# A change to a kernel

A Trainium2 kernel in Tile for eight cores. Each change is traced through the code before it is run; then its result is given, and at the end why.

## The inputs

From the reference program:

~~~python
kernel_name = 'mk_seq_postln_d1_jaxref_r4_e8e2b7'
~~~

The reference program's inputs, by name, type and shape, before any split over the cores:

~~~text
L0_attn_x: bfloat16 [8, 512, 256]
L0_attn_Wk: bfloat16 [256, 256]
L0_attn_Wq: bfloat16 [256, 256]
L0_attn_Wv: bfloat16 [256, 256]
L0_attn_Wo: bfloat16 [256, 256]
L0_attn_bo: bfloat16 [256]
L0_attn_kln_g: bfloat16 [16]
L0_attn_kln_b: bfloat16 [16]
L0_attn_qln_g: bfloat16 [16]
L0_attn_qln_b: bfloat16 [16]
L0_ffn_router_w: bfloat16 [8, 256]
L0_ffn_router_b: bfloat16 [8]
L0_ffn_temperature: bfloat16 [1]
L0_ffn_wg: bfloat16 [8, 256, 512]
L0_ffn_wp: bfloat16 [8, 256, 512]
L0_ffn_wo: bfloat16 [8, 512, 256]
~~~

## The kernel

This version passes the check below.

~~~python
import concourse.bass as bass
import concourse.tile as tile
from concourse import mybir
F32 = mybir.dt.float32
BF = mybir.dt.bfloat16
I32 = mybir.dt.int32
ALU = mybir.AluOpType
ACTF = mybir.ActivationFunctionType
AX = mybir.AxisListType
EPS = 1e-5
def input_shard_spec():
    return {"L0_attn_x": (("core_a", "core_b", "hbm"), None, None)}
def kernel(tc, ins, outs):
    nc = tc.nc
    out = outs[0]
    x_d = ins["L0_attn_x"]
    with (
        tc.sbuf_pool(name="const", bufs=1) as cp,
        tc.sbuf_pool(name="wts", bufs=1) as wp_,
        tc.sbuf_pool(name="act", bufs=1) as ap_,
        tc.sbuf_pool(name="work", bufs=3) as wk,
        tc.psum_pool(name="ps_s", bufs=2) as ps_s,
        tc.psum_pool(name="ps_a", bufs=1) as ps_a,
        tc.psum_pool(name="ps_m", bufs=1) as ps_m,
        tc.psum_pool(name="ps_o", bufs=2) as ps_o,
        tc.manual_schedule(engines={mybir.EngineType.PE, mybir.EngineType.DVE, mybir.EngineType.Activation, mybir.EngineType.Pool}),
    ):
        nc.scalar.preload_act_table_set("natural_log_exp_and_others")
        x_tok = ap_.tile([128, 4, 256], BF, name="x_tok")
        Wsb = {n: wp_.tile([128, 2, 256], BF, name=f"sb_{n}") for n in ("Wk", "Wq", "Wv", "Wo")}
        def load_w(eng, n):
            eng.dma_start(out=Wsb[n][:], in_=ins["L0_attn_" + n].rearrange("(b p) e -> p b e", p=128))
        p4 = cp.tile([16, 4], BF, name="p4")
        def load_p(eng, i):
            n = ("qln_g", "qln_b", "kln_g", "kln_b")[i]
            eng.dma_start(out=p4[:, i:i + 1], in_=ins["L0_attn_" + n].rearrange("(d o) -> d o", o=1))
        for hf in range(2):
            nc.sync.dma_start(out=x_tok[:, 2 * hf:2 * hf + 2], in_=x_d[0, 256 * hf:256 * hf + 256].rearrange("(b p) e -> p b e", p=128))
        load_w(nc.scalar, "Wk")
        load_w(nc.scalar, "Wq")
        load_p(nc.sync, 0)
        load_p(nc.sync, 1)
        load_p(nc.scalar, 2)
        load_p(nc.scalar, 3)
        load_w(nc.sync, "Wv")
        load_w(nc.sync, "Wo")
        rwb = cp.tile([8, 256], BF, name="rwb")
        nc.sync.dma_start(out=rwb[:], in_=ins["L0_ffn_router_w"][:, :])
        bo_b = cp.tile([128, 256], BF, name="bo_b")
        nc.sync.dma_start(out=bo_b[:], in_=ins["L0_attn_bo"][:].partition_broadcast(128))
        rb_b = cp.tile([128, 8], BF, name="rb_b")
        nc.sync.dma_start(out=rb_b[:], in_=ins["L0_ffn_router_b"][:].partition_broadcast(128))
        tmp_b = cp.tile([128, 1], BF, name="tmp_b")
        nc.sync.dma_start(out=tmp_b[:], in_=ins["L0_ffn_temperature"][:].partition_broadcast(128))
        wg = [wp_.tile([128, 2, 2, 512], BF, name=f"wg{h}") for h in range(4)]
        wpj = [wp_.tile([128, 2, 2, 512], BF, name=f"wpj{h}") for h in range(4)]
        wo = [wp_.tile([128, 2, 4, 256], BF, name=f"wo{h}") for h in range(4)]
        for h in range(4):
            e = slice(2 * h, 2 * h + 2)
            nc.sync.dma_start(out=wg[h][:], in_=ins["L0_ffn_wg"][e].rearrange("e (k p) f -> p e k f", p=128))
        for h in range(4):
            e = slice(2 * h, 2 * h + 2)
            nc.sync.dma_start(out=wpj[h][:], in_=ins["L0_ffn_wp"][e].rearrange("e (k p) f -> p e k f", p=128))
            nc.sync.dma_start(out=wo[h][:], in_=ins["L0_ffn_wo"][e].rearrange("e (k p) f -> p e k f", p=128))
        warm = cp.tile([128, 512], BF, name="warm")
        nc.vector.memset(warm[:], 0.0)
        ident = cp.tile([128, 128], BF, name="ident")
        nc.vector.memset(ident[:], 0.0)
        blk = cp.tile([128, 8, 16], BF, name="blk")
        nc.vector.memset(blk[:], 1.0 / 16)
        nc.gpsimd.affine_select(out=ident[:], in_=ident[:], compare_op=ALU.not_equal, fill=1.0, base=0, pattern=[[-1, 128]], channel_multiplier=1)
        nc.gpsimd.affine_select(out=blk[:], in_=blk[:], compare_op=ALU.is_ge, fill=0.0, base=0, pattern=[[-16, 8], [0, 16]], channel_multiplier=1)
        nc.gpsimd.affine_select(out=blk[:], in_=blk[:], compare_op=ALU.is_ge, fill=0.0, base=15, pattern=[[16, 8], [0, 16]], channel_multiplier=-1)
        blk2 = blk[:].rearrange("p a b -> p (a b)")
        epsc = cp.tile([128, 1], F32, name="epsc")
        nc.vector.memset(epsc[:], EPS)
        mhalf = cp.tile([128, 1], F32, name="mhalf")
        nc.vector.memset(mhalf[:], -0.5)
        va = ap_.tile([128, 4, 16, 17], BF, name="va")
        nc.vector.memset(va[:, :, :, 16:17], 1.0)
        onesf = cp.tile([128, 128], F32, name="onesf")
        nc.vector.memset(onesf[:], 1.0)
        e0 = cp.tile([128, 128], BF, name="e0")
        nc.vector.memset(e0[:], 0.0)
        nc.vector.memset(e0[0:1, :], 1.0)
        cen = cp.tile([128, 128], BF, name="cen")
        nc.vector.tensor_tensor(out=cen[:], in0=ident[:], in1=blk2, op=ALU.subtract)
        r16 = cp.tile([16, 8, 16], BF, name="r16")
        nc.vector.tensor_copy(r16[:], ident[0:16, 0:16].unsqueeze(1).to_broadcast([16, 8, 16]))
        identf = cp.tile([128, 128], F32, name="identf")
        nc.gpsimd.tensor_copy(identf[:], ident[:])
        aTs = ap_.tile([128, 2, 512], BF, name="aTs")
        nc.gpsimd.memset(aTs[:], 0.0)
        xT = ap_.tile([128, 2, 512], BF, name="xT")
        WT = {n: wp_.tile([128, 2, 256], BF, name=f"T_{n}") for n in Wsb}
        pwarm = ps_o.tile([128, 512], F32, name="pwarm", tag="o")
        for _ in range(5):
            nc.tensor.matmul(pwarm[:], lhsT=warm[:, 0:128], rhs=warm[:], start=True, stop=True, skip_group_check=True)
        def xT_part(k):
            pt = ps_a.tile([128, 512], BF, name="pt", tag="a")
            for b in range(4):
                nc.tensor.transpose(pt[:, b * 128:(b + 1) * 128], x_tok[:, b, k * 128:(k + 1) * 128], ident[:])
            (nc.scalar.copy if k else nc.vector.tensor_copy)(xT[:, k, :], pt[:])
        def wT_cen(n):
            pw = ps_m.tile([128, 512], F32, name="pw", tag="m")
            for k in range(2):
                for fb in range(2):
                    nc.tensor.matmul(pw[:, k * 256 + fb * 128:k * 256 + fb * 128 + 128], lhsT=Wsb[n][:, fb, k * 128:(k + 1) * 128], rhs=cen[:], start=True, stop=True, skip_group_check=True)
            return pw
        def wT_plain(n, cp_eng):
            pw = ps_m.tile([128, 512], BF, name="pwb", tag="m")
            for k in range(2):
                for fb in range(2):
                    nc.tensor.transpose(pw[:, k * 256 + fb * 128:k * 256 + fb * 128 + 128], Wsb[n][:, fb, k * 128:(k + 1) * 128], ident[:])
            cp_eng(WT[n][:].rearrange("p k f -> p (k f)"), pw[:])
        kT = [ap_.tile([128, 512], BF, name=f"kT{c}") for c in range(2)]
        qm = [ap_.tile([128, 4, 8, 128], BF, name=f"qm{c}") for c in range(2)]
        nt = {}
        def qk_mm(n, c, pq):
            for k in range(2):
                nc.tensor.matmul(pq, lhsT=WT[n][:, k, c * 128:(c + 1) * 128], rhs=xT[:, k, :], start=(k == 0), stop=(k == 1))
            sq = wk.tile([128, 512], BF, name="sq")
            nc.scalar.activation(sq[:], pq, ACTF.Square)
            nt[n, c] = [pq, sq]
        def qk_var(n, c, pv):
            nc.tensor.matmul(pv, lhsT=blk2, rhs=nt[n, c][1][:], start=True, stop=True)
            rs = wk.tile([128, 512], F32, name="rs")
            nc.scalar.activation(rs[:], pv, ACTF.Ln, bias=epsc[:])
            nc.scalar.activation(rs[:], rs[:], ACTF.Exp, scale=-0.5)
            nt[n, c].append(rs)
        def qk_mul(n, c):
            pq, _, rs = nt[n, c]
            qn = wk.tile([128, 512], BF, name="qn")
            nc.vector.tensor_tensor(out=qn[:], in0=pq, in1=rs[:], op=ALU.mult)
            nt[n, c].append(qn)
        def k_fin(c):
            nc.vector.tensor_scalar(out=kT[c][:], in0=nt["Wk", c][3][:], scalar1=gb[:, 2:3], scalar2=gb[:, 3:4], op0=ALU.mult, op1=ALU.add)
        def q_fin(c, heads, eng):
            qv = nt["Wq", c][3][:].rearrange("p (b i) -> p b i", b=4)
            for a in heads:
                eng.tensor_scalar(out=qm[c][:, :, a, :], in0=qv, scalar1=sc[:, a:a + 1], scalar2=bs[:, a:a + 1], op0=ALU.mult, op1=ALU.add)
        def v_part(h):
            pv = ps_s.tile([128, 2, 512], F32, name="pv", tag="s")
            for i in range(2):
                b = 2 * h + i
                for k in range(2):
                    nc.tensor.matmul(pv[:, i, 0:256], lhsT=xT[:, k, b * 128:(b + 1) * 128], rhs=WT["Wv"][:, k, :], start=(k == 0), stop=(k == 1))
            nc.scalar.copy(va[:, 2 * h:2 * h + 2, :, 0:16], pv[:, :, 0:256].rearrange("p b (h d) -> p b h d", d=16))
        gb = cp.tile([128, 4], F32, name="gb")
        sc = cp.tile([128, 8], F32, name="sc")
        bs = cp.tile([128, 8], F32, name="bs")
        pw = wT_cen("Wk")
        nc.vector.tensor_copy(WT["Wk"][:, 0, :], pw[:, 0:256])
        nc.scalar.copy(WT["Wk"][:, 1, :], pw[:, 256:512])
        xT_part(0)
        xT_part(1)
        pw = wT_cen("Wq")
        nc.vector.tensor_copy(WT["Wq"][:, 0, :], pw[:, 0:256])
        nc.scalar.copy(WT["Wq"][:, 1, :], pw[:, 256:512])
        pgb4 = ps_a.tile([128, 4], F32, name="pgb4", tag="a")
        nc.tensor.matmul(pgb4[:], lhsT=r16[:].rearrange("p a d -> p (a d)"), rhs=p4[:], start=True, stop=True)
        pk0 = ps_s.tile([128, 2, 512], F32, name="pk0", tag="s")
        pq0 = ps_s.tile([128, 2, 512], F32, name="pq0", tag="s")
        qk_mm("Wk", 0, pk0[:, 0])
        qk_mm("Wq", 0, pq0[:, 0])
        nc.vector.tensor_copy(gb[:], pgb4[:])
        nc.vector.tensor_scalar(out=sc[:], in0=blk[:, :, 0], scalar1=gb[:, 0:1], scalar2=None, op0=ALU.mult)
        nc.vector.tensor_scalar(out=bs[:], in0=blk[:, :, 0], scalar1=gb[:, 1:2], scalar2=None, op0=ALU.mult)
        qk_var("Wk", 0, pk0[:, 1])
        pk1 = ps_o.tile([128, 512], F32, name="pk1", tag="o")
        qk_mm("Wk", 1, pk1[:])
        qk_var("Wq", 0, pq0[:, 1])
        pq1 = ps_a.tile([128, 512], F32, name="pq1", tag="a")
        qk_mm("Wq", 1, pq1[:])
        wT_plain("Wv", nc.vector.tensor_copy)
        qk_mul("Wk", 0)
        k_fin(0)
        qk_mul("Wq", 0)
        q_fin(0, (2, 3, 7), nc.gpsimd)
        q_fin(0, (0, 1), nc.vector)
        pkv = ps_o.tile([128, 512], F32, name="pkv", tag="o")
        qk_var("Wk", 1, pkv[:])
        v_part(0)
        q_fin(0, (4, 5, 6), nc.vector)
        qk_mul("Wk", 1)
        pqv = ps_m.tile([128, 512], F32, name="pqv", tag="m")
        qk_var("Wq", 1, pqv[:])
        v_part(1)
        k_fin(1)
        qk_mul("Wq", 1)
        q_fin(1, (2, 3, 7), nc.gpsimd)
        q_fin(1, (0, 1, 4, 5, 6), nc.vector)
        wT_plain("Wo", nc.vector.tensor_copy)
        rwf = cp.tile([8, 256], F32, name="rwf")
        nc.gpsimd.tensor_copy(rwf[:], rwb[:])
        rwT = cp.tile([128, 2, 8], F32, name="rwT")
        itemp = cp.tile([128, 1], F32, name="itemp")
        nitemp = cp.tile([128, 1], F32, name="nitemp")
        rbt = cp.tile([128, 8], F32, name="rbt")
        srw = cp.tile([128, 8], F32, name="srw")
        def router_setup():
            prw = ps_a.tile([128, 2, 8], F32, name="prw", tag="a")
            for k in range(2):
                nc.tensor.transpose(prw[:, k, :], rwf[:, k * 128:(k + 1) * 128], identf[0:8, 0:8])
            nc.vector.tensor_copy(rwT[:], prw[:])
            psr = ps_a.tile([128, 8], F32, name="psr", tag="a")
            for k in range(2):
                nc.tensor.matmul(psr[:], lhsT=onesf[:], rhs=rwT[:, k, :], start=(k == 0), stop=(k == 1))
            nc.vector.tensor_copy(srw[:], psr[:])
            nc.vector.tensor_scalar(out=itemp[:], in0=tmp_b[:], scalar1=0.1, scalar2=None, op0=ALU.max)
            nc.vector.reciprocal(itemp[:], itemp[:])
            nc.vector.tensor_scalar(out=nitemp[:], in0=itemp[:], scalar1=-1.0, scalar2=None, op0=ALU.mult)
            nc.vector.tensor_scalar(out=rbt[:], in0=rb_b[:], scalar1=itemp[:], scalar2=None, op0=ALU.mult)
        x1 = ap_.tile([128, 4, 256], F32, name="x1")
        x1b = ap_.tile([128, 4, 256], BF, name="x1b")
        x1T = ap_.tile([128, 2, 512], BF, name="x1T")
        la = ap_.tile([128, 4, 8], F32, name="la")
        cm = ap_.tile([8, 4], F32, name="cm")
        IBS = (2, 0, 1, 3)
        banks = [(ib, cg, j) for ib in IBS for cg in range(4) for j in range(ib + 1)]
        units = [banks[i:i + 2] for i in range(0, len(banks), 2)]
        last_unit = {}
        for u, un in enumerate(units):
            for ib, cg, j in un:
                last_unit[ib, cg] = u
        Pt = {}
        def do_S(u):
            st = ps_s.tile([128, 2, 512], F32, name="st", tag="s")
            P = wk.tile([128, 2, 512], BF, name="P", tag="P", bufs=6)
            for i, (ib, cg, j) in enumerate(units[u]):
                c, hg = cg // 2, cg % 2
                nc.tensor.matmul(st[:, i, :], lhsT=kT[c][:, j * 128:(j + 1) * 128], rhs=qm[c][:, ib, 4 * hg:4 * hg + 4, :], start=True, stop=True)
            nc.scalar.activation(P[:], st[:], ACTF.Exp)
            for i, (ib, cg, j) in enumerate(units[u]):
                if j == ib:
                    pv = P[:, i, :].rearrange("p (h i) -> p h i", i=128)
                    nc.gpsimd.affine_select(out=pv, in_=pv, compare_op=ALU.is_ge, fill=0.0, base=0, pattern=[[0, 4], [1, 128]], channel_multiplier=-1)
                Pt[ib, cg, j] = P[:, i, :]
        po = {}
        def do_AV(ib, cg):
            if cg == 0:
                po[ib] = ps_o.tile([128, 16, 17], F32, name="po", tag="o")
            for a in range(4):
                h = 4 * cg + a
                for j in range(ib + 1):
                    nc.tensor.matmul(po[ib][:, h, :], lhsT=Pt[ib, cg, j][:, a * 128:(a + 1) * 128], rhs=va[:, j, h, :], start=(j == 0), stop=(j == ib), skip_group_check=True)
        ch = {}
        def ch0(ib):
            rc = wk.tile([128, 16], F32, name="rc")
            nc.vector.reciprocal(rc[:], po[ib][:, :, 16])
            at = wk.tile([128, 16, 16], BF, name="at")
            nc.vector.tensor_tensor(out=at[:], in0=po[ib][:, :, 0:16], in1=rc[:].unsqueeze(2).to_broadcast([128, 16, 16]), op=ALU.mult)
            ch[ib, "at"] = at
        def ch1(ib):
            cs = slice(ib * 128, ib * 128 + 128)
            py = ps_a.tile([128, 512], F32, name="py", tag="a")
            ch[ib, "py"] = py
            nc.tensor.matmul(py[:, 0:256], lhsT=ident[:], rhs=x_tok[:, ib, :], start=True, stop=False, skip_group_check=True)
            nc.tensor.matmul(py[:, 0:256], lhsT=ident[:], rhs=bo_b[:], start=False, stop=False, skip_group_check=True)
            for k in range(2):
                nc.tensor.matmul(py[:, 256 + k * 128:384 + k * 128], lhsT=ident[:], rhs=xT[:, k, cs], start=False, stop=False, skip_group_check=True)
                nc.tensor.matmul(py[:, 256 + k * 128:384 + k * 128], lhsT=bo_b[:, k * 128:(k + 1) * 128], rhs=e0[:], start=False, stop=False, skip_group_check=True)
            atv = ch[ib, "at"][:].rearrange("p h d -> p (h d)")
            pt = ps_m.tile([128, 2, 128], BF, name="ptt", tag="m")
            for k in range(2):
                nc.tensor.transpose(pt[:, k, :], atv[:, k * 128:(k + 1) * 128], ident[:])
            aT = wk.tile([128, 2, 128], BF, name="aT")
            nc.vector.tensor_tensor(out=aT[:], in0=pt[:], in1=aTs[:, :, cs], op=ALU.add)
            ch[ib, "aT"] = aT
        def ch2(ib):
            py, aT = ch[ib, "py"], ch[ib, "aT"]
            for k in range(2):
                for f in range(2):
                    nc.tensor.matmul(py[:, 256 + k * 128:384 + k * 128], lhsT=WT["Wo"][:, f, k * 128:(k + 1) * 128], rhs=aT[:, f, :], start=False, stop=(f == 1), skip_group_check=True)
            for f in range(2):
                nc.tensor.matmul(py[:, 0:256], lhsT=aT[:, f, :], rhs=WT["Wo"][:, f, :], start=False, stop=(f == 1), skip_group_check=True)
            yT = wk.tile([128, 2, 128], F32, name="yT", bufs=2)
            nc.scalar.copy(yT[:].rearrange("p k t -> p (k t)"), py[:, 256:512])
            ch[ib, "yT"] = yT
            st = wk.tile([128, 6], F32, name="bnst")
            nc.vector.bn_stats(out=st[:], in_=py[:, 0:256])
            mv = wk.tile([128, 2], F32, name="bnmv")
            nc.vector.bn_aggr(out=mv[:], in_=st[:])
            rs = wk.tile([128, 1], F32, name="bnrs")
            nc.vector.tensor_tensor(out=rs[:], in0=mv[:, 1:2], in1=epsc[:], op=ALU.add)
            nc.gpsimd.tensor_tensor(out=rs[:], in0=rs[:], in1=mhalf[:], op=ALU.pow)
            ch[ib, "mv"], ch[ib, "rs"] = mv, rs
        def ch3(ib):
            mv, rs, yT = ch[ib, "mv"], ch[ib, "rs"], ch[ib, "yT"]
            pr = ps_m.tile([128, 8], F32, name="pr", tag="m")
            for k in range(2):
                nc.tensor.matmul(pr[:], lhsT=yT[:, k, :], rhs=rwT[:, k, :], start=(k == 0), stop=(k == 1))
            nc.vector.tensor_scalar(out=x1[:, ib, :], in0=ch[ib, "py"][:, 0:256], scalar1=mv[:, 0:1], scalar2=rs[:], op0=ALU.subtract, op1=ALU.mult)
            nc.gpsimd.tensor_copy(x1b[:, ib, :], x1[:, ib, :])
            s0 = wk.tile([128, 8], F32, name="s0")
            nc.vector.scalar_tensor_tensor(out=s0[:], in0=srw[:], scalar=mv[:, 0:1], in1=pr[:], op0=ALU.mult, op1=ALU.subtract)
            nrs = wk.tile([128, 1], F32, name="nrs")
            nc.vector.tensor_tensor(out=nrs[:], in0=rs[:], in1=nitemp[:], op=ALU.mult)
            s1 = wk.tile([128, 8], F32, name="s1")
            nc.vector.scalar_tensor_tensor(out=s1[:], in0=s0[:], scalar=nrs[:], in1=rbt[:], op0=ALU.mult, op1=ALU.add)
            mx = wk.tile([128, 1], F32, name="mx")
            nc.vector.tensor_reduce(out=mx[:], in_=s1[:], axis=AX.X, op=ALU.max, negate=True)
            ch[ib, "s1"], ch[ib, "mx"] = s1, mx
        def ch4(ib):
            cs = slice(ib * 128, ib * 128 + 128)
            ex = wk.tile([128, 8], F32, name="ex")
            es = wk.tile([128, 1], F32, name="es")
            nc.scalar.activation(ex[:], ch[ib, "s1"][:], ACTF.Exp, bias=ch[ib, "mx"][:], accum_out=es[:])
            nc.scalar.activation(es[:], es[:], ACTF.Ln)
            ch[ib, "es"] = es
            pt = ps_a.tile([128, 2, 128], BF, name="px1", tag="a")
            for k in range(2):
                nc.tensor.transpose(pt[:, k, :], x1b[:, ib, k * 128:(k + 1) * 128], ident[:])
            nc.vector.tensor_copy(x1T[:, :, cs], pt[:])
        def ch5(ib):
            nc.vector.tensor_scalar(out=la[:, ib, :], in0=ch[ib, "s1"][:], scalar1=ch[ib, "mx"][:], scalar2=ch[ib, "es"][:], op0=ALU.add, op1=ALU.subtract)
        def ch6(ib):
            pl = ps_m.tile([8, 128], F32, name="pl", tag="m")
            nc.tensor.transpose(pl[:], la[:, ib, :], identf[:])
            nc.vector.tensor_reduce(out=cm[:, ib:ib + 1], in_=pl[:], axis=AX.X, op=ALU.max)
        rg = [ap_.tile([128, 8, 4, 128], BF, name=f"rg{b}") for b in range(4)]
        gq = []
        def g_mm(dst, b, e):
            for f in range(4):
                for k in range(2):
                    nc.tensor.matmul(dst[:, f * 128:(f + 1) * 128], lhsT=wg[e // 2][:, e % 2, k, f * 128:(f + 1) * 128], rhs=x1T[:, k, b * 128:b * 128 + 128], start=(k == 0), stop=(k == 1), skip_group_check=True)
        def g_one(b, e):
            pg = ps_m.tile([128, 512], F32, name="pg", tag="m")
            g_mm(pg, b, e)
            nc.vector.tensor_scalar(out=rg[b][:, e].rearrange("p f t -> p (f t)"), in0=pg[:], scalar1=0.0, scalar2=None, op0=ALU.max)
        def g_two(b, e):
            pg = ps_s.tile([128, 2, 512], F32, name="pg2", tag="s")
            g_mm(pg[:, 0], b, e)
            g_mm(pg[:, 1], b, e + 1)
            nc.scalar.activation(rg[b][:, e:e + 2].rearrange("p e f t -> p e (f t)"), pg[:], ACTF.Relu)
        def fill(n):
            for _ in range(n):
                if not gq:
                    return
                b, e = gq.pop(0)
                if late[0] and e % 2 == 0:
                    gq.pop(0)
                    g_two(b, e)
                else:
                    g_one(b, e)
        late = [False]
        A = wk.tile([128, 4, 8], F32, name="A")
        G = wk.tile([128, 4, 8], BF, name="G")
        def row_sum():
            r = wk.tile([128, 4], F32, name="rsum")
            nc.vector.tensor_reduce(out=r[:], in_=A[:], axis=AX.X, op=ALU.add)
            return r
        def row_scale(r):
            nc.vector.reciprocal(r[:], r[:])
            nc.vector.tensor_tensor(out=A[:], in0=A[:], in1=r[:].unsqueeze(2).to_broadcast([128, 4, 8]), op=ALU.mult)
        def sink0():
            cmx = wk.tile([8, 1], F32, name="cmx")
            nc.vector.tensor_reduce(out=cmx[:], in_=cm[:], axis=AX.X, op=ALU.max)
            cmb = wk.tile([8, 128], F32, name="cmb")
            nc.vector.tensor_copy(cmb[:], cmx[:].to_broadcast([8, 128]))
            pc = ps_a.tile([128, 8], F32, name="pc", tag="a")
            nc.tensor.matmul(pc[:], lhsT=cmb[:], rhs=identf[0:8, 0:8], start=True, stop=True)
            nc.vector.tensor_tensor(out=la[:], in0=la[:], in1=pc[:].unsqueeze(1).to_broadcast([128, 4, 8]), op=ALU.subtract)
            nc.scalar.activation(A[:], la[:], ACTF.Exp)
        def sink_it(it):
            if it > 0:
                row_scale(row_sum())
            pcs = ps_a.tile([128, 8], F32, name="pcs", tag="a")
            for b in range(4):
                nc.tensor.matmul(pcs[:], lhsT=onesf[:], rhs=A[:, b, :], start=(b == 0), stop=(b == 3))
            rcs = wk.tile([128, 8], F32, name="rcs")
            nc.vector.reciprocal(rcs[:], pcs[:])
            nc.vector.tensor_tensor(out=A[:], in0=A[:], in1=rcs[:].unsqueeze(1).to_broadcast([128, 4, 8]), op=ALU.mult)
        def sink_end():
            r = row_sum()
            nc.vector.tensor_scalar(out=r[:], in0=r[:], scalar1=1e-8, scalar2=None, op0=ALU.add)
            row_scale(r)
            v8 = wk.tile([128, 4, 8], F32, name="v8")
            rep = wk.tile([128, 4, 8], F32, name="rep")
            vs = wk.tile([128, 4], F32, name="vs")
            for b in range(4):
                nc.vector.max(out=v8[:, b, :], in_=A[:, b, :])
            nc.vector.tensor_tensor(out=vs[:], in0=v8[:, :, 0], in1=v8[:, :, 1], op=ALU.add)
            nc.vector.tensor_scalar(out=vs[:], in0=vs[:], scalar1=1e-8, scalar2=None, op0=ALU.add)
            nc.vector.reciprocal(vs[:], vs[:])
            nc.vector.memset(v8[:, :, 2:8], -7.0)
            for b in range(4):
                nc.vector.match_replace(out=rep[:, b, :], in_to_replace=v8[:, b, :], in_values=A[:, b, :], imm_value=-1.0)
            nc.vector.tensor_scalar(out=rep[:], in0=rep[:], scalar1=0.0, scalar2=None, op0=ALU.is_lt)
            nc.vector.tensor_tensor(out=A[:], in0=A[:], in1=rep[:], op=ALU.mult)
            nc.vector.tensor_tensor(out=G[:], in0=A[:], in1=vs[:].unsqueeze(2).to_broadcast([128, 4, 8]), op=ALU.mult)
        xg = ap_.tile([128, 8, 2, 512], BF, name="xg")
        def gate_x(e):
            pgb = ps_a.tile([128, 512], F32, name="pgb", tag="a")
            for b in range(4):
                nc.tensor.matmul(pgb[:, b * 128:(b + 1) * 128], lhsT=G[:, b, e:e + 1].to_broadcast([128, 128]), rhs=ident[:], start=True, stop=True, skip_group_check=True)
            gbs = wk.tile([128, 512], BF, name="gbs", bufs=2)
            nc.scalar.copy(gbs[:], pgb[:])
            nc.vector.tensor_tensor(out=xg[:, e], in0=x1T[:], in1=gbs[:].unsqueeze(1).to_broadcast([128, 2, 512]), op=ALU.mult)
        hs = {}
        def p_two(b, e):
            pp = ps_s.tile([128, 2, 512], F32, name="pp", tag="s")
            for i in range(2):
                for f in range(4):
                    for k in range(2):
                        nc.tensor.matmul(pp[:, i, f * 128:(f + 1) * 128], lhsT=wpj[e // 2][:, i, k, f * 128:(f + 1) * 128], rhs=xg[:, e + i, k, b * 128:b * 128 + 128], start=(k == 0), stop=(k == 1), skip_group_check=True)
            h = wk.tile([128, 2, 4, 128], BF, name="h")
            nc.vector.tensor_tensor(out=h[:].rearrange("p e f t -> p e (f t)"), in0=rg[b][:, e:e + 2].rearrange("p e f t -> p e (f t)"), in1=pp[:], op=ALU.mult)
            hs[b, e] = h
        acc = {}
        fin = [ap_.tile([128, 256], BF, name=f"fin{b}") for b in range(4)]
        every = [ap_.tile([128, 8, 256], BF, name=f"every{b}") for b in range(4)]
        def down_two(b, e):
            if e == 0:
                acc[b] = ps_o.tile([128, 256], F32, name="acc", tag="o")
            for i in range(2):
                for f in range(4):
                    nc.tensor.matmul(acc[b][:], lhsT=hs[b, e][:, i, f, :], rhs=wo[e // 2][:, i, f, :], start=(e + i == 0 and f == 0), stop=(e + i == 7 and f == 3), skip_group_check=True)
        with tc.collective(replica_groups=[list(range(8))], shared_outs=[t[:] for t in every], sems=4) as cc:
            def finish_block(b):
                y = wk.tile([128, 256], F32, name="y2")
                nc.vector.scalar_tensor_tensor(out=y[:], in0=x1[:, b, :], scalar=2.0, in1=acc[b][:], op0=ALU.mult, op1=ALU.add)
                layernorm(nc, wk, y, fin[b][:], epsc, mhalf)
                cc.remote_dma_broadcast_einops(every[b][:], fin[b][:], remote_sem=cc.sems[b], repeat="R p f -> S p R f")
                cc.wait_inc(cc.sems[b], 16, acquire=[every[b][:]])
                nc.sync.dma_start(out=out[:, b * 128:(b + 1) * 128, :].rearrange("r p e -> p r e"), in_=every[b][:])
            todo = {}
            def at_step(u, f, *a):
                todo.setdefault(u, []).append((f, a))
            n = len(units)
            start = -9
            for (ib, cg), u in last_unit.items():
                at_step(u + 2, do_AV, ib, cg)
                if cg == 3:
                    start = max(u + 2, start + 5)
                    for i, f in enumerate((ch0, ch1, ch2, None, ch3, ch4, ch5, ch6)):
                        if f:
                            at_step(start + i, f, ib)
                    at_step(start + 6, gq.extend, [(ib, e) for e in range(8)])
            at_step(2, router_setup)
            for u in range(start + 9):
                if u < n:
                    do_S(u)
                else:
                    late[0] = True
                for f, a in todo.get(u, ()):
                    f(*a)
                fill(1)
            sink0()
            fill(1)
            for it in range(3):
                sink_it(it)
                fill(1)
            sink_end()
            fill(len(gq) // 2 - 2)
            gate_x(0)
            fill(1)
            gate_x(1)
            fill(1)
            gate_x(2)
            gate_x(3)
            pend = None
            for b in range(4):
                for e in range(0, 8, 2):
                    p_two(b, e)
                    if b == 0 and e < 4:
                        gate_x(e + 4)
                        gate_x(e + 5)
                    if pend:
                        down_two(*pend)
                        if pend[1] == 6:
                            finish_block(pend[0])
                    pend = (b, e)
            down_two(*pend)
            finish_block(3)
def layernorm(nc, wk, y, dst, epsc, mhalf):
    st = wk.tile([128, 6], F32, name="bnst")
    nc.vector.bn_stats(out=st[:], in_=y[:])
    mv = wk.tile([128, 2], F32, name="bnmv")
    nc.vector.bn_aggr(out=mv[:], in_=st[:])
    rs = wk.tile([128, 1], F32, name="bnrs")
    nc.vector.tensor_tensor(out=rs[:], in0=mv[:, 1:2], in1=epsc[:], op=ALU.add)
    nc.gpsimd.tensor_tensor(out=rs[:], in0=rs[:], in1=mhalf[:], op=ALU.pow)
    nc.vector.tensor_scalar(out=dst, in0=y[:], scalar1=mv[:, 0:1], scalar2=rs[:], op0=ALU.subtract, op1=ALU.mult)
~~~

## The check

Each version is built for the chip and then run in the instruction-level simulator with its race detector on. The run must end, and the outputs must be finite and agree with the reference within bounds. A version can fail by a data race, a semaphore race, a deadlock, NaN or inf, wrong values, a read of memory that it has not written, or a refusal by the build. The simulator fills memory that was never written with NaN and refuses most reads of bytes that still belong to an earlier tile. Tile gives a tile its slot at its first write; tiles of one tag take their slots in the order in which the code first writes them, while other ready work may be reordered; a deadlock over slots is found when the kernel is built.

## Change 1, to the kernel above

~~~diff
--- before.py
+++ after.py
@@ -91,28 +91,33 @@
         nc.gpsimd.tensor_copy(identf[:], ident[:])
         aTs = ap_.tile([128, 2, 512], BF, name="aTs")
         nc.gpsimd.memset(aTs[:], 0.0)
+        half_bank = ps_m.tile([128, 2, 256], F32, name="half_bank")
+        halves = [0]
+        def half():
+            halves[0] += 1
+            return half_bank[:, halves[0] % 2]
         xT = ap_.tile([128, 2, 512], BF, name="xT")
         WT = {n: wp_.tile([128, 2, 256], BF, name=f"T_{n}") for n in Wsb}
         pwarm = ps_o.tile([128, 512], F32, name="pwarm", tag="o")
         for _ in range(5):
             nc.tensor.matmul(pwarm[:], lhsT=warm[:, 0:128], rhs=warm[:], start=True, stop=True, skip_group_check=True)
         def xT_part(k):
-            pt = ps_a.tile([128, 512], BF, name="pt", tag="a")
+            pt = ps_o.tile([128, 512], BF, name="pt", tag="o") if k else ps_a.tile([128, 512], BF, name="pt", tag="a")
             for b in range(4):
                 nc.tensor.transpose(pt[:, b * 128:(b + 1) * 128], x_tok[:, b, k * 128:(k + 1) * 128], ident[:])
             (nc.scalar.copy if k else nc.vector.tensor_copy)(xT[:, k, :], pt[:])
-        def wT_cen(n):
-            pw = ps_m.tile([128, 512], F32, name="pw", tag="m")
+        def wT_cen(n, pw):
             for k in range(2):
                 for fb in range(2):
                     nc.tensor.matmul(pw[:, k * 256 + fb * 128:k * 256 + fb * 128 + 128], lhsT=Wsb[n][:, fb, k * 128:(k + 1) * 128], rhs=cen[:], start=True, stop=True, skip_group_check=True)
-            return pw
+            nc.vector.tensor_copy(WT[n][:, 0, :], pw[:, 0:256])
+            nc.scalar.copy(WT[n][:, 1, :], pw[:, 256:512])
         def wT_plain(n, cp_eng):
-            pw = ps_m.tile([128, 512], BF, name="pwb", tag="m")
+            pw = half().bitcast(BF)
             for k in range(2):
                 for fb in range(2):
                     nc.tensor.transpose(pw[:, k * 256 + fb * 128:k * 256 + fb * 128 + 128], Wsb[n][:, fb, k * 128:(k + 1) * 128], ident[:])
-            cp_eng(WT[n][:].rearrange("p k f -> p (k f)"), pw[:])
+            cp_eng(WT[n][:].rearrange("p k f -> p (k f)"), pw)
         kT = [ap_.tile([128, 512], BF, name=f"kT{c}") for c in range(2)]
         qm = [ap_.tile([128, 4, 8, 128], BF, name=f"qm{c}") for c in range(2)]
         nt = {}
@@ -124,7 +129,7 @@
             nt[n, c] = [pq, sq]
         def qk_var(n, c, pv):
             nc.tensor.matmul(pv, lhsT=blk2, rhs=nt[n, c][1][:], start=True, stop=True)
-            rs = wk.tile([128, 512], F32, name="rs")
+            rs = wk.tile([128, 512], F32, name="rs", bufs=2)
             nc.scalar.activation(rs[:], pv, ACTF.Ln, bias=epsc[:])
             nc.scalar.activation(rs[:], rs[:], ACTF.Exp, scale=-0.5)
             nt[n, c].append(rs)
@@ -139,58 +144,58 @@
             qv = nt["Wq", c][3][:].rearrange("p (b i) -> p b i", b=4)
             for a in heads:
                 eng.tensor_scalar(out=qm[c][:, :, a, :], in0=qv, scalar1=sc[:, a:a + 1], scalar2=bs[:, a:a + 1], op0=ALU.mult, op1=ALU.add)
-        def v_part(h):
-            pv = ps_s.tile([128, 2, 512], F32, name="pv", tag="s")
+        def v_part(h, pv):
             for i in range(2):
                 b = 2 * h + i
                 for k in range(2):
-                    nc.tensor.matmul(pv[:, i, 0:256], lhsT=xT[:, k, b * 128:(b + 1) * 128], rhs=WT["Wv"][:, k, :], start=(k == 0), stop=(k == 1))
-            nc.scalar.copy(va[:, 2 * h:2 * h + 2, :, 0:16], pv[:, :, 0:256].rearrange("p b (h d) -> p b h d", d=16))
+                    nc.tensor.matmul(pv[:, i * 256:i * 256 + 256], lhsT=xT[:, k, b * 128:(b + 1) * 128], rhs=WT["Wv"][:, k, :], start=(k == 0), stop=(k == 1), skip_group_check=True)
+            nc.scalar.copy(va[:, 2 * h:2 * h + 2, :, 0:16], pv.rearrange("p (b h d) -> p b h d", b=2, d=16))
         gb = cp.tile([128, 4], F32, name="gb")
         sc = cp.tile([128, 8], F32, name="sc")
         bs = cp.tile([128, 8], F32, name="bs")
-        pw = wT_cen("Wk")
-        nc.vector.tensor_copy(WT["Wk"][:, 0, :], pw[:, 0:256])
-        nc.scalar.copy(WT["Wk"][:, 1, :], pw[:, 256:512])
+        wkq = ps_s.tile([128, 2, 512], F32, name="wkq", tag="s")
+        wT_cen("Wk", wkq[:, 0])
         xT_part(0)
         xT_part(1)
-        pw = wT_cen("Wq")
-        nc.vector.tensor_copy(WT["Wq"][:, 0, :], pw[:, 0:256])
-        nc.scalar.copy(WT["Wq"][:, 1, :], pw[:, 256:512])
-        pgb4 = ps_a.tile([128, 4], F32, name="pgb4", tag="a")
-        nc.tensor.matmul(pgb4[:], lhsT=r16[:].rearrange("p a d -> p (a d)"), rhs=p4[:], start=True, stop=True)
+        wT_cen("Wq", wkq[:, 1])
+        pq0 = ps_s.tile([128, 2, 512], F32, name="pq0", tag="s")
+        qk_mm("Wq", 0, pq0[:, 0])
         pk0 = ps_s.tile([128, 2, 512], F32, name="pk0", tag="s")
-        pq0 = ps_s.tile([128, 2, 512], F32, name="pq0", tag="s")
         qk_mm("Wk", 0, pk0[:, 0])
-        qk_mm("Wq", 0, pq0[:, 0])
-        nc.vector.tensor_copy(gb[:], pgb4[:])
+        pgb4 = half()[:, 0:4]
+        nc.tensor.matmul(pgb4, lhsT=r16[:].rearrange("p a d -> p (a d)"), rhs=p4[:], start=True, stop=True)
+        nc.vector.tensor_copy(gb[:], pgb4)
         nc.vector.tensor_scalar(out=sc[:], in0=blk[:, :, 0], scalar1=gb[:, 0:1], scalar2=None, op0=ALU.mult)
         nc.vector.tensor_scalar(out=bs[:], in0=blk[:, :, 0], scalar1=gb[:, 1:2], scalar2=None, op0=ALU.mult)
+        qk_var("Wq", 0, pq0[:, 1])
+        wT_plain("Wv", nc.vector.tensor_copy)
         qk_var("Wk", 0, pk0[:, 1])
+        pq1 = ps_o.tile([128, 512], F32, name="pq1", tag="o")
+        qk_mm("Wq", 1, pq1[:])
         pk1 = ps_o.tile([128, 512], F32, name="pk1", tag="o")
         qk_mm("Wk", 1, pk1[:])
-        qk_var("Wq", 0, pq0[:, 1])
-        pq1 = ps_a.tile([128, 512], F32, name="pq1", tag="a")
-        qk_mm("Wq", 1, pq1[:])
-        wT_plain("Wv", nc.vector.tensor_copy)
+        wT_plain("Wo", nc.vector.tensor_copy)
+        qk_mul("Wq", 0)
+        q_fin(0, (0, 1), nc.vector)
         qk_mul("Wk", 0)
         k_fin(0)
-        qk_mul("Wq", 0)
-        q_fin(0, (2, 3, 7), nc.gpsimd)
-        q_fin(0, (0, 1), nc.vector)
-        pkv = ps_o.tile([128, 512], F32, name="pkv", tag="o")
-        qk_var("Wk", 1, pkv[:])
-        v_part(0)
-        q_fin(0, (4, 5, 6), nc.vector)
+        q_fin(0, (2, 3), nc.vector)
+        qkv1 = ps_s.tile([128, 2, 512], F32, name="qkv1", tag="s")
+        qk_var("Wq", 1, qkv1[:, 0])
+        qk_var("Wk", 1, qkv1[:, 1])
+        q_fin(0, (4, 5), nc.gpsimd)
+        q_fin(0, (6, 7), nc.vector)
+        pvv = ps_a.tile([128, 512], F32, name="pvv", tag="a")
+        v_part(0, pvv[:])
+        qk_mul("Wq", 1)
+        q_fin(1, (0, 1), nc.vector)
         qk_mul("Wk", 1)
-        pqv = ps_m.tile([128, 512], F32, name="pqv", tag="m")
-        qk_var("Wq", 1, pqv[:])
-        v_part(1)
         k_fin(1)
-        qk_mul("Wq", 1)
-        q_fin(1, (2, 3, 7), nc.gpsimd)
-        q_fin(1, (0, 1, 4, 5, 6), nc.vector)
-        wT_plain("Wo", nc.vector.tensor_copy)
+        q_fin(1, (5, 6, 7), nc.gpsimd)
+        q_fin(1, (2, 3, 4), nc.vector)
+        def v_late():
+            pvv = ps_a.tile([128, 512], F32, name="pvv", tag="a")
+            v_part(1, pvv[:])
         rwf = cp.tile([8, 256], F32, name="rwf")
         nc.gpsimd.tensor_copy(rwf[:], rwb[:])
         rwT = cp.tile([128, 2, 8], F32, name="rwT")
@@ -236,20 +241,23 @@
                     pv = P[:, i, :].rearrange("p (h i) -> p h i", i=128)
                     nc.gpsimd.affine_select(out=pv, in_=pv, compare_op=ALU.is_ge, fill=0.0, base=0, pattern=[[0, 4], [1, 128]], channel_multiplier=-1)
                 Pt[ib, cg, j] = P[:, i, :]
-        po = {}
+        pob = [ps_o.tile([128, 3, 136], F32, name=f"pob{i}", tag="o") for i in range(2)]
+        def po(ib, i):
+            return pob[i][:, IBS.index(ib) % 3]
         def do_AV(ib, cg):
-            if cg == 0:
-                po[ib] = ps_o.tile([128, 16, 17], F32, name="po", tag="o")
             for a in range(4):
                 h = 4 * cg + a
                 for j in range(ib + 1):
-                    nc.tensor.matmul(po[ib][:, h, :], lhsT=Pt[ib, cg, j][:, a * 128:(a + 1) * 128], rhs=va[:, j, h, :], start=(j == 0), stop=(j == ib), skip_group_check=True)
+                    nc.tensor.matmul(po(ib, cg // 2)[:, (h % 8) * 17:(h % 8) * 17 + 17], lhsT=Pt[ib, cg, j][:, a * 128:(a + 1) * 128], rhs=va[:, j, h, :], start=(j == 0), stop=(j == ib), skip_group_check=True)
         ch = {}
         def ch0(ib):
             rc = wk.tile([128, 16], F32, name="rc")
-            nc.vector.reciprocal(rc[:], po[ib][:, :, 16])
             at = wk.tile([128, 16, 16], BF, name="at")
-            nc.vector.tensor_tensor(out=at[:], in0=po[ib][:, :, 0:16], in1=rc[:].unsqueeze(2).to_broadcast([128, 16, 16]), op=ALU.mult)
+            pv = [po(ib, i).rearrange("p (h d) -> p h d", d=17) for i in range(2)]
+            for i in range(2):
+                nc.vector.reciprocal(rc[:, 8 * i:8 * i + 8], pv[i][:, :, 16])
+            for i in range(2):
+                nc.vector.tensor_tensor(out=at[:, 8 * i:8 * i + 8], in0=pv[i][:, :, 0:16], in1=rc[:, 8 * i:8 * i + 8].unsqueeze(2).to_broadcast([128, 8, 16]), op=ALU.mult)
             ch[ib, "at"] = at
         def ch1(ib):
             cs = slice(ib * 128, ib * 128 + 128)
@@ -261,11 +269,11 @@
                 nc.tensor.matmul(py[:, 256 + k * 128:384 + k * 128], lhsT=ident[:], rhs=xT[:, k, cs], start=False, stop=False, skip_group_check=True)
                 nc.tensor.matmul(py[:, 256 + k * 128:384 + k * 128], lhsT=bo_b[:, k * 128:(k + 1) * 128], rhs=e0[:], start=False, stop=False, skip_group_check=True)
             atv = ch[ib, "at"][:].rearrange("p h d -> p (h d)")
-            pt = ps_m.tile([128, 2, 128], BF, name="ptt", tag="m")
-            for k in range(2):
-                nc.tensor.transpose(pt[:, k, :], atv[:, k * 128:(k + 1) * 128], ident[:])
+            pt = po(ib, 0)[:, 0:128].bitcast(BF).rearrange("p (k t) -> p k t", k=2)
+            for k in range(2):
+                nc.tensor.transpose(pt[:, k], atv[:, k * 128:(k + 1) * 128], ident[:])
             aT = wk.tile([128, 2, 128], BF, name="aT")
-            nc.vector.tensor_tensor(out=aT[:], in0=pt[:], in1=aTs[:, :, cs], op=ALU.add)
+            nc.vector.tensor_tensor(out=aT[:], in0=pt, in1=aTs[:, :, cs], op=ALU.add)
             ch[ib, "aT"] = aT
         def ch2(ib):
             py, aT = ch[ib, "py"], ch[ib, "aT"]
@@ -287,13 +295,13 @@
             ch[ib, "mv"], ch[ib, "rs"] = mv, rs
         def ch3(ib):
             mv, rs, yT = ch[ib, "mv"], ch[ib, "rs"], ch[ib, "yT"]
-            pr = ps_m.tile([128, 8], F32, name="pr", tag="m")
-            for k in range(2):
-                nc.tensor.matmul(pr[:], lhsT=yT[:, k, :], rhs=rwT[:, k, :], start=(k == 0), stop=(k == 1))
+            pr = po(ib, 1)[:, 128:136]
+            for k in range(2):
+                nc.tensor.matmul(pr, lhsT=yT[:, k, :], rhs=rwT[:, k, :], start=(k == 0), stop=(k == 1), skip_group_check=True)
             nc.vector.tensor_scalar(out=x1[:, ib, :], in0=ch[ib, "py"][:, 0:256], scalar1=mv[:, 0:1], scalar2=rs[:], op0=ALU.subtract, op1=ALU.mult)
             nc.gpsimd.tensor_copy(x1b[:, ib, :], x1[:, ib, :])
             s0 = wk.tile([128, 8], F32, name="s0")
-            nc.vector.scalar_tensor_tensor(out=s0[:], in0=srw[:], scalar=mv[:, 0:1], in1=pr[:], op0=ALU.mult, op1=ALU.subtract)
+            nc.vector.scalar_tensor_tensor(out=s0[:], in0=srw[:], scalar=mv[:, 0:1], in1=pr, op0=ALU.mult, op1=ALU.subtract)
             nrs = wk.tile([128, 1], F32, name="nrs")
             nc.vector.tensor_tensor(out=nrs[:], in0=rs[:], in1=nitemp[:], op=ALU.mult)
             s1 = wk.tile([128, 8], F32, name="s1")
@@ -308,42 +316,43 @@
             nc.scalar.activation(ex[:], ch[ib, "s1"][:], ACTF.Exp, bias=ch[ib, "mx"][:], accum_out=es[:])
             nc.scalar.activation(es[:], es[:], ACTF.Ln)
             ch[ib, "es"] = es
-            pt = ps_a.tile([128, 2, 128], BF, name="px1", tag="a")
-            for k in range(2):
-                nc.tensor.transpose(pt[:, k, :], x1b[:, ib, k * 128:(k + 1) * 128], ident[:])
-            nc.vector.tensor_copy(x1T[:, :, cs], pt[:])
+            pt = po(ib, 0)[:, 0:128].bitcast(BF).rearrange("p (k t) -> p k t", k=2)
+            for k in range(2):
+                nc.tensor.transpose(pt[:, k], x1b[:, ib, k * 128:(k + 1) * 128], ident[:])
+            nc.vector.tensor_copy(x1T[:, :, cs], pt)
         def ch5(ib):
             nc.vector.tensor_scalar(out=la[:, ib, :], in0=ch[ib, "s1"][:], scalar1=ch[ib, "mx"][:], scalar2=ch[ib, "es"][:], op0=ALU.add, op1=ALU.subtract)
         def ch6(ib):
-            pl = ps_m.tile([8, 128], F32, name="pl", tag="m")
-            nc.tensor.transpose(pl[:], la[:, ib, :], identf[:])
-            nc.vector.tensor_reduce(out=cm[:, ib:ib + 1], in_=pl[:], axis=AX.X, op=ALU.max)
+            pl = po(ib, 1)[0:8, 0:128]
+            nc.tensor.transpose(pl, la[:, ib, :], identf[:])
+            nc.vector.tensor_reduce(out=cm[:, ib:ib + 1], in_=pl, axis=AX.X, op=ALU.max)
         rg = [ap_.tile([128, 8, 4, 128], BF, name=f"rg{b}") for b in range(4)]
         gq = []
-        def g_mm(dst, b, e):
-            for f in range(4):
+        def g_mm(dst, b, e, fs):
+            for i, f in enumerate(fs):
                 for k in range(2):
-                    nc.tensor.matmul(dst[:, f * 128:(f + 1) * 128], lhsT=wg[e // 2][:, e % 2, k, f * 128:(f + 1) * 128], rhs=x1T[:, k, b * 128:b * 128 + 128], start=(k == 0), stop=(k == 1), skip_group_check=True)
-        def g_one(b, e):
-            pg = ps_m.tile([128, 512], F32, name="pg", tag="m")
-            g_mm(pg, b, e)
-            nc.vector.tensor_scalar(out=rg[b][:, e].rearrange("p f t -> p (f t)"), in0=pg[:], scalar1=0.0, scalar2=None, op0=ALU.max)
-        def g_two(b, e):
-            pg = ps_s.tile([128, 2, 512], F32, name="pg2", tag="s")
-            g_mm(pg[:, 0], b, e)
-            g_mm(pg[:, 1], b, e + 1)
-            nc.scalar.activation(rg[b][:, e:e + 2].rearrange("p e f t -> p e (f t)"), pg[:], ACTF.Relu)
+                    nc.tensor.matmul(dst[:, i * 128:(i + 1) * 128], lhsT=wg[e // 2][:, e % 2, k, f * 128:(f + 1) * 128], rhs=x1T[:, k, b * 128:b * 128 + 128], start=(k == 0), stop=(k == 1), skip_group_check=True)
         def fill(n):
             for _ in range(n):
                 if not gq:
                     return
                 b, e = gq.pop(0)
-                if late[0] and e % 2 == 0:
-                    gq.pop(0)
-                    g_two(b, e)
-                else:
-                    g_one(b, e)
-        late = [False]
+                for h in range(2):
+                    pg = half()
+                    g_mm(pg, b, e, (2 * h, 2 * h + 1))
+                    nc.vector.tensor_scalar(out=rg[b][:, e, 2 * h:2 * h + 2, :].rearrange("p f t -> p (f t)"), in0=pg, scalar1=0.0, scalar2=None, op0=ALU.max)
+        late = []
+        def fill_late(n):
+            for _ in range(n):
+                if not gq:
+                    return
+                b, e = gq.pop(0)
+                if not late:
+                    pg = ps_s.tile([128, 2, 512], F32, name="pg2", tag="s")
+                    late.extend([pg[:, 0], pg[:, 1]])
+                dst = late.pop(0)
+                g_mm(dst, b, e, range(4))
+                nc.scalar.activation(rg[b][:, e].rearrange("p f t -> p (f t)"), dst, ACTF.Relu)
         A = wk.tile([128, 4, 8], F32, name="A")
         G = wk.tile([128, 4, 8], BF, name="G")
         def row_sum():
@@ -365,11 +374,11 @@
         def sink_it(it):
             if it > 0:
                 row_scale(row_sum())
-            pcs = ps_a.tile([128, 8], F32, name="pcs", tag="a")
-            for b in range(4):
-                nc.tensor.matmul(pcs[:], lhsT=onesf[:], rhs=A[:, b, :], start=(b == 0), stop=(b == 3))
+            pcs = ps_a.tile([128, 4, 8], F32, name="pcs", tag="a")
+            nc.tensor.matmul(pcs[:], lhsT=onesf[:], rhs=A[:], start=True, stop=True)
             rcs = wk.tile([128, 8], F32, name="rcs")
-            nc.vector.reciprocal(rcs[:], pcs[:])
+            nc.vector.tensor_reduce(out=rcs[:], in_=pcs[:].rearrange("p b e -> p e b"), axis=AX.X, op=ALU.add)
+            nc.vector.reciprocal(rcs[:], rcs[:])
             nc.vector.tensor_tensor(out=A[:], in0=A[:], in1=rcs[:].unsqueeze(1).to_broadcast([128, 4, 8]), op=ALU.mult)
         def sink_end():
             r = row_sum()
@@ -391,7 +400,7 @@
             nc.vector.tensor_tensor(out=G[:], in0=A[:], in1=vs[:].unsqueeze(2).to_broadcast([128, 4, 8]), op=ALU.mult)
         xg = ap_.tile([128, 8, 2, 512], BF, name="xg")
         def gate_x(e):
-            pgb = ps_a.tile([128, 512], F32, name="pgb", tag="a")
+            pgb = ps_o.tile([128, 512], F32, name="pgb", tag="o")
             for b in range(4):
                 nc.tensor.matmul(pgb[:, b * 128:(b + 1) * 128], lhsT=G[:, b, e:e + 1].to_broadcast([128, 128]), rhs=ident[:], start=True, stop=True, skip_group_check=True)
             gbs = wk.tile([128, 512], BF, name="gbs", bufs=2)
@@ -412,14 +421,14 @@
         every = [ap_.tile([128, 8, 256], BF, name=f"every{b}") for b in range(4)]
         def down_two(b, e):
             if e == 0:
-                acc[b] = ps_o.tile([128, 256], F32, name="acc", tag="o")
+                acc[b] = half()
             for i in range(2):
                 for f in range(4):
-                    nc.tensor.matmul(acc[b][:], lhsT=hs[b, e][:, i, f, :], rhs=wo[e // 2][:, i, f, :], start=(e + i == 0 and f == 0), stop=(e + i == 7 and f == 3), skip_group_check=True)
+                    nc.tensor.matmul(acc[b], lhsT=hs[b, e][:, i, f, :], rhs=wo[e // 2][:, i, f, :], start=(e + i == 0 and f == 0), stop=(e + i == 7 and f == 3), skip_group_check=True)
         with tc.collective(replica_groups=[list(range(8))], shared_outs=[t[:] for t in every], sems=4) as cc:
             def finish_block(b):
                 y = wk.tile([128, 256], F32, name="y2")
-                nc.vector.scalar_tensor_tensor(out=y[:], in0=x1[:, b, :], scalar=2.0, in1=acc[b][:], op0=ALU.mult, op1=ALU.add)
+                nc.vector.scalar_tensor_tensor(out=y[:], in0=x1[:, b, :], scalar=2.0, in1=acc[b], op0=ALU.mult, op1=ALU.add)
                 layernorm(nc, wk, y, fin[b][:], epsc, mhalf)
                 cc.remote_dma_broadcast_einops(every[b][:], fin[b][:], remote_sem=cc.sems[b], repeat="R p f -> S p R f")
                 cc.wait_inc(cc.sems[b], 16, acquire=[every[b][:]])
@@ -432,31 +441,32 @@
             for (ib, cg), u in last_unit.items():
                 at_step(u + 2, do_AV, ib, cg)
                 if cg == 3:
-                    start = max(u + 2, start + 5)
+                    start = max(u + 2, start + 4)
                     for i, f in enumerate((ch0, ch1, ch2, None, ch3, ch4, ch5, ch6)):
                         if f:
                             at_step(start + i, f, ib)
                     at_step(start + 6, gq.extend, [(ib, e) for e in range(8)])
-            at_step(2, router_setup)
+            at_step(1, v_late)
+            at_step(3, router_setup)
             for u in range(start + 9):
                 if u < n:
                     do_S(u)
-                else:
-                    late[0] = True
+                    if gq:
+                        fill(1)
                 for f, a in todo.get(u, ()):
                     f(*a)
-                fill(1)
+                    if u >= n and f not in (ch0, ch5):
+                        fill_late(1)
             sink0()
-            fill(1)
+            fill_late(1)
             for it in range(3):
                 sink_it(it)
-                fill(1)
+                fill_late(3)
             sink_end()
-            fill(len(gq) // 2 - 2)
+            fill_late(max(0, len(gq) - 3))
             gate_x(0)
-            fill(1)
             gate_x(1)
-            fill(1)
+            fill_late(3)
             gate_x(2)
             gate_x(3)
             pend = None
~~~

### Trace

1. The hunks in order.
- `half_bank`: one [128,2,256] F32 tile in ps_m. `half()` returns alternate 1 KiB halves.
- `xT_part(1)` moves to ps_o tag "o". `wT_cen` takes its destination and does the copies. `wT_plain` writes a half viewed as BF.
- "rs" gets bufs=2. `v_part` writes one bank.
- The prologue is reordered: `wkq`, `pq0`, `pk0`, `qkv1` on tag "s"; `pq1`, `pk1` on "o"; `pvv` on "a"; `v_late` is put off.
- `pob`: two [128,3,136] tiles hold the AV sums of all blocks, and ch1, ch3, ch4 and ch6 reuse their bytes.
- `fill` uses halves. `fill_late` shares a two-bank tile between two calls.
- `sink_it` uses one matmul and a reduce. `gate_x` moves to "o". `acc` moves to halves.
- The chain spacing goes from 5 to 4, with new step contents.

2. PSUM space. ps_s holds 2 × 4 KiB = 4 banks, ps_a 1, ps_o 2. ps_m now holds only `half_bank`, 2×256×4 = 2048 bytes, one bank. The total is 8 banks. `pob` is 3×136×4 = 1632 bytes, which fits one bank. SBUF shrinks by one "rs" buffer of 2 KiB.

3. Can tag "s" lock up? First writes run wkq, pq0, pk0, qkv1, st. `pk0` takes wkq's slot, and wkq's last readers are the `wT_cen("Wq", wkq[:, 1])` copies, already issued. `qkv1` takes pq0's slot, whose last reader is `qk_mul("Wq", 0)`, printed before it. The first `st` takes pk0's slot (last read in `qk_mul("Wk", 0)`) and the second takes qkv1's, last read in the `Ln` of `qk_var("Wk", 1, ...)`. No release comes after its claimant.

4. Tag "o": pwarm, pt, pq1, pk1, pob0, pob1, then pgb. pq1 follows pwarm; pk1 follows pt, which ACT copies in `xT_part(1)`. pob0 needs `qk_mul("Wq", 1)` and pob1 needs `qk_mul("Wk", 1)`, both before the steps. pgb comes after the step loop, where ch4 and ch6 of ib=3 have ended. Tag "a": pt, pvv, pvv, prw, psr, py four times, pc, pcs; its py lifetimes are checked in step 7.

5. SBUF rotations. With "rs" at 2, the third writer is Wq c=1 and needs the reader `qk_mul("Wq", 0)`, which is earlier. The fourth needs `qk_mul("Wk", 0)`, also earlier. "sq" has 3 buffers, and its fourth writer, `qk_mm("Wk", 1, ...)`, follows `qk_var("Wq", 0, ...)`. "qn" has 3, and its fourth, `qk_mul("Wk", 1)`, follows all of `q_fin(0, ...)`: heads (0,1), (2,3), (4,5), (6,7). For c=1 the heads are (0,1), (5,6,7), (2,3,4), so all eight planes of qm are written.

6. The step table. There are 12+4+8+16 = 40 banks, so 20 units. For ib=2 the last units are 1, 2, 4, 5, so AV runs at steps 3, 4, 6, 7 and start = 7. For ib=0 they are 6, 6, 7, 7, so AV is at 8, 8, 9, 9 and start = max(9, 11) = 11. For ib=1 they are 8 to 11, AV at 10 to 13, start 15. For ib=3 they are 13, 15, 17, 19, AV at 15, 17, 19, 21, start 21. At step 21 do_AV(3,3) is inserted before ch0(3).

7. Is py held too long at spacing 4? ch1 is at start+1 and ch3, its last reader, at start+4. For ib=2 that is 8 and 11; ib=0 opens py at 12 and closes at 15; ib=1 runs 16 to 19; ib=3 runs 22 to 25. Each opens at least one step after the previous close. `v_late` at 1 and `router_setup` at 3 precede step 8.

8. Does AV read va before it is written? do_AV(2,0) at step 3 reads va blocks 0, 1, 2. `v_part(0, ...)` writes 0 and 1, and `at_step(1, v_late)` writes 2 and 3. The ones column comes from the memset. The rearrange `(b h d)` of 512 columns gives 2×16×16, matching the va slice.

9. The shared pob slots. `IBS.index(ib) % 3` gives 0 for ib=2, 1 for ib=0, 2 for ib=1, and 0 again for ib=3. Do blocks 2 and 3 collide? Block 2's ch4 on pob0 is at 12 and ch6 on pob1 at 14. Block 3's first AV into pob0 is at 15 and into pob1 (cg=2) at 19. Every use of the old bytes precedes the overwrite in code, so the tile's write-after-read tracking closes it.

10. Reuse inside a block. ch1 writes columns 0 to 127 of po(ib,0) after ch0 read both halves. ch4 overwrites them after `aT` took them. ch3 writes columns 128 to 135 of po(ib,1), which head 7 of that half used until ch0. ch6 writes rows 0 to 7, columns 0 to 127. The BF view is 256 elements as (2,128), each run even and starting on a 4-byte boundary, so the pair rule for 2-byte transposes in the Trainium skill ("PSUM — Partial Sum Buffer") places each element at its own address.

11. Written bits. That page says a first matmul clears the bits of the whole bank in its quadrants, and a 2-byte transpose clears them too. Can that cut an open sum? In pob each head's j loop is consecutive on PE, and pr's two matmuls are consecutive. py is open across ch1 and ch2 in its own bank, while the transposes between go to pob. g_mm pairs are adjacent in k. No group in pob is open when another begins; data already summed stays.

12. `acc` is the long group: it stays open over 32 matmuls in half_bank. Who else writes that bank then? gate_x goes to tag "o", p_two to "s", and fill_late to "s"; the last `fill` is at step 19. acc[1] first writes after down_two(0,6) and finish_block(0), since the iteration (1,2) issues down_two(1,0). Its clear cannot harm acc[0], which gets no further matmul. The halves alternate, so acc[1] lies beside acc[0] while DVE reads it; the same-bank dependency within one tile orders PE and DVE.

13. fill and fill_late. gq gets 8 entries at step 13. Fills at 14 to 19 take 6 of 32, leaving 26 for fill_late, an even count, so 13 tiles are each used in both halves. During the step loop no do_S follows step 19, so no st stands between them. `fill_late(max(0, len(gq) - 3))` and then `fill_late(3)` empty the queue before p_two reads rg. x1T is written at start+5 and queued at start+6.

14. sink_it: `rhs=A[:]` has 32 columns, so pcs[p,b,e] is the column sum of block b, and the reduce over b gives the former sum. VectorE reads one PSUM input, legal. pgb4 fills columns 0 to 3 of half 1 and gb reads those four; Wv then takes half 0 and Wo half 1, each [128,512] BF = 1 KiB.

15. Operands and engines. Pool still gets only SBUF: `q_fin` reads qn, sc and bs. ch0 writes rc in two 8-column halves, and at likewise; both are complete before use. `acc[b]` is the only PSUM operand of its instruction. The `bitcast` method itself is not printed; its sizes and alignment fit.

16. Weighing. No fault stands. The riskiest new access is block 3's AV into slot 0 of pob, closed by `at_step(u + 2, do_AV, ib, cg)` landing at step 15, after ch6(2) at 14. Next is acc in the shared bank, closed by no other writer of half_bank after step 19. The remaining doubt is how the dependency tracking treats the BF views. The forecast is a pass.

Verdict before the run: it passes the check (chance of passing: 83 in 100).

### Result

The version passed the check.

## Why change 1 passed

A near version deadlocked:

~~~text
concourse.bass_interp.DeadlockException: Deadlock detected!
Tile py_602 (needed by I-603, InstMatmult from kernel.py::264) is waiting for a slot of tag 'a' of pool 'ps_a' (bufs=1); all of that tag's slots are held by py_481.
If the tiles on a line above must be live at the same time, raise bufs= for their tag or give some of them another tag.
Core 0, ins I-604, InstMatmult from kernel.py::265 deadlocked waiting for instruction I-603, InstMatmult from kernel.py::264 to start in instruction I-604
Core 0, ins I-605, InstMatmult from kernel.py::267 deadlocked waiting for instruction I-604, InstMatmult from kernel.py::265 to start in instruction I-605
[cut]
~~~

From that version to this one (the hunks that bear on the fault; 2 others are left out):

~~~diff
--- before.py
+++ after.py
@@ -242,19 +242,21 @@
                     nc.gpsimd.affine_select(out=pv, in_=pv, compare_op=ALU.is_ge, fill=0.0, base=0, pattern=[[0, 4], [1, 128]], channel_multiplier=-1)
                 Pt[ib, cg, j] = P[:, i, :]
-        po, pob = {}, {}
+        pob = [ps_o.tile([128, 3, 136], F32, name=f"pob{i}", tag="o") for i in range(2)]
+        def po(ib, i):
+            return pob[i][:, IBS.index(ib) % 3]
         def do_AV(ib, cg):
-            if cg == 0:
-                pob[ib] = ps_o.tile([128, 512], F32, name="po", tag="o")
-                po[ib] = pob[ib][:, 0:272].rearrange("p (h d) -> p h d", d=17)
             for a in range(4):
                 h = 4 * cg + a
                 for j in range(ib + 1):
-                    nc.tensor.matmul(po[ib][:, h], lhsT=Pt[ib, cg, j][:, a * 128:(a + 1) * 128], rhs=va[:, j, h, :], start=(j == 0), stop=(j == ib), skip_group_check=True)
+                    nc.tensor.matmul(po(ib, cg // 2)[:, (h % 8) * 17:(h % 8) * 17 + 17], lhsT=Pt[ib, cg, j][:, a * 128:(a + 1) * 128], rhs=va[:, j, h, :], start=(j == 0), stop=(j == ib), skip_group_check=True)
         ch = {}
         def ch0(ib):
             rc = wk.tile([128, 16], F32, name="rc")
-            nc.vector.reciprocal(rc[:], po[ib][:, :, 16])
             at = wk.tile([128, 16, 16], BF, name="at")
-            nc.vector.tensor_tensor(out=at[:], in0=po[ib][:, :, 0:16], in1=rc[:].unsqueeze(2).to_broadcast([128, 16, 16]), op=ALU.mult)
+            pv = [po(ib, i).rearrange("p (h d) -> p h d", d=17) for i in range(2)]
+            for i in range(2):
+                nc.vector.reciprocal(rc[:, 8 * i:8 * i + 8], pv[i][:, :, 16])
+            for i in range(2):
+                nc.vector.tensor_tensor(out=at[:, 8 * i:8 * i + 8], in0=pv[i][:, :, 0:16], in1=rc[:, 8 * i:8 * i + 8].unsqueeze(2).to_broadcast([128, 8, 16]), op=ALU.mult)
             ch[ib, "at"] = at
         def ch1(ib):
@@ -315,5 +317,5 @@
             nc.scalar.activation(es[:], es[:], ACTF.Ln)
             ch[ib, "es"] = es
-            pt = ch[ib, "py"][:, 384:512].bitcast(BF).rearrange("p (k t) -> p k t", k=2)
+            pt = po(ib, 0)[:, 0:128].bitcast(BF).rearrange("p (k t) -> p k t", k=2)
             for k in range(2):
                 nc.tensor.transpose(pt[:, k], x1b[:, ib, k * 128:(k + 1) * 128], ident[:])
@@ -322,5 +324,5 @@
             nc.vector.tensor_scalar(out=la[:, ib, :], in0=ch[ib, "s1"][:], scalar1=ch[ib, "mx"][:], scalar2=ch[ib, "es"][:], op0=ALU.add, op1=ALU.subtract)
         def ch6(ib):
-            pl = ch[ib, "py"][0:8, 256:384]
+            pl = po(ib, 1)[0:8, 0:128]
             nc.tensor.transpose(pl, la[:, ib, :], identf[:])
             nc.vector.tensor_reduce(out=cm[:, ib:ib + 1], in_=pl, axis=AX.X, op=ALU.max)
@@ -440,5 +442,5 @@
                 at_step(u + 2, do_AV, ib, cg)
                 if cg == 3:
-                    start = max(u + 2, start + 5)
+                    start = max(u + 2, start + 4)
                     for i, f in enumerate((ch0, ch1, ch2, None, ch3, ch4, ch5, ch6)):
                         if f:
~~~

The tightest place is the single slot of tag "a" that `py` holds. `ch1` claims it, and here the last reader is the `x1` write in `ch3`, because `ch4` and `ch6` now use `po(ib, 0)[:, 0:128]` and `po(ib, 1)[0:8, 0:128]`. With `start + 4`, block 2 holds `py` over steps 8 to 11 and block 0 claims it at 12; block 0 closes at 15, block 1 claims at 16.

In the near version `pl = ch[ib, "py"][0:8, 256:384]` kept `py` alive until `ch6`, at `start + 7`, while `start + 5` put the next `ch1` at `start + 6`. For block 2 that is a release at 14 against a claim at 13. PE is under `manual_schedule`, so the `ch6` transpose sits behind the waiting matmul. The message agrees: `py_602` waits for a slot of 'a', all held by `py_481`, and the following PE instructions queue up behind I-603. The pair is likely blocks 0 and 2.

The rule comes from code and message: with one buffer, every PE instruction that the tile's last use waits for must come before the next claimant in PE order. The three-part `pob` tiles supply the room, and block 3 reuses part 0 at step 15, after block 2's `ch6` at 14.

On a chip. No chip run of this version is shown, and a pass in the simulator leaves that open.

The trace in hindsight. The forecast was right. Step 7 decided it: `py` runs 8 to 11, 12 to 15, 16 to 19 and 22 to 25, as recounted. Step 9 closes the other half: block 3 enters `pob` at 15 and 19, after block 2's uses at 12 and 14. Step 16 ranks the `pob` reuse as riskiest, while the near version broke on the `py` lifetime that step 7 closes. The build and run settle the doubts of steps 15 and 16 about `bitcast` and the tracking of BF views, for the simulator only.

To carry over. When a later stage of a software pipeline reuses an earlier stage's PSUM tile in a one-buffer tag, compare the step of its last use with the step of the next block's first write on the manually ordered engine, and recount both whenever the spacing changes.
